# A change to a kernel

A Trainium2 kernel in raw Bass. Each change is traced through the code before it is run; then its result is given, and at the end why.

## The inputs

From the reference program:

~~~python
kernel_name = 'mk_adaln_attn_ffn_d2_seqx_r8_929da6'
~~~

The reference program's inputs, by name, type and shape:

~~~text
x: float32 [4, 256, 256]
fside_BxSxS_0: float32 [4, 256, 256]
cond_512: float32 [4, 64]
L0_cond_w: float32 [256]
L0_cond_u: float32 [256]
L0_attn_w_qkv: float32 [256, 768]
L0_attn_w_o: float32 [256, 256]
L0_attn_dw1: float32 [256, 1, 4, 128]
L0_attn_qkw: float32 [1, 4, 128, 4, 16]
L0_attn_dd_w: float32 [256, 1, 64]
L0_cond2_w: float32 [256]
L0_cond2_u: float32 [256]
L0_ffn_router_w: float32 [16, 256]
L0_ffn_w_gate: float32 [16, 256, 176]
L0_ffn_w_up: float32 [16, 256, 176]
L0_ffn_w_down: float32 [16, 176, 256]
L0_ffn_sh_gate: float32 [256, 704]
L0_ffn_sh_up: float32 [256, 704]
L0_ffn_sh_down: float32 [704, 256]
L0_ffn_sh_gate_w: float32 [256, 1]
L1_cond_w: float32 [256]
L1_cond_u: float32 [256]
L1_attn_wq: float32 [256, 256]
L1_attn_wk: float32 [256, 64]
L1_attn_wv: float32 [256, 64]
L1_attn_wo: float32 [256, 256]
L1_cond2_w: float32 [256]
L1_cond2_u: float32 [256]
L1_ffn_W1: float32 [8, 256, 512]
L1_ffn_b1: float32 [8, 512]
L1_ffn_W2: float32 [8, 512, 512]
L1_ffn_b2: float32 [8, 512]
L1_ffn_W3: float32 [8, 512, 256]
L1_ffn_b3: float32 [8, 256]
L1_ffn_Wg: float32 [256, 8]
L1_ffn_bg: float32 [8]
~~~

## The kernel

This version passes the check below. Parts that the changes do not touch are left out, as marked.

~~~python
from contextlib import ExitStack
import concourse.bass as bass
from concourse import mybir
import numpy as np
F32 = mybir.dt.float32
BF16 = mybir.dt.bfloat16
F16 = mybir.dt.float16
U32 = mybir.dt.uint32
ALU = mybir.AluOpType
ACT = mybir.ActivationFunctionType
X = mybir.AxisListType.X
P = 128
B, T, C = 4, 256, 256
NT = B * T
CT = C // P
TT = T // P
BANK = 512
N0, HD0 = 16, 16
# ... lines 19 to 58 left out
LATE = 4 * B - FIRST_LATE
# ... lines 60 to 66 stand in the diff
MASKED = -1.0e30
class Steps:
    def __init__(self, eng, own):
        self.eng, self.own, self.n = eng, own, 0
        self.last = None
    def __call__(self, ins):
        ins.then_inc(self.own, 1)
        self.n += 1
        self.last = (self.own, self.n)
    def tell(self, ins, sem, value):
        ins.then_inc(sem, 1)
        self.last = (sem, value)
    def settle(self):
        self.eng.wait_ge(*self.last)
def spread(ap, axis, n):
    shape = list(ap.shape)
    return ap.unsqueeze(axis).broadcast_to(shape[:axis] + [n] + shape[axis:])
def build(nc, d, out, slots0, made0, slots, split1, made1):
    ctx = ExitStack()
    with ctx:
        def sb(name, *shape, dt=F32):
            return ctx.enter_context(nc.sbuf_tensor(name, [P, *shape], dt))
        def sem(name):
            return ctx.enter_context(nc.semaphore(name))
# ... lines 91 to 99 left out
        ident = sb("ident", P)
# ... lines 101 to 105 left out
        xc = sb("xc", CT, T)
# ... lines 107 to 110 left out
        arena = sb("arena", ARENA)
        at = [0]
        def cut(*shape, dt=F32, of=None):
            of = arena if of is None else of
            n = int(np.prod(shape)) // (2 if dt == F16 else 1)
            a = of[:, at[0]:at[0] + n]
            at[0] += n
            assert at[0] <= of.shape[1]
            if dt != F32:
                a = a.bitcast(dt)
            if len(shape) > 1:
                names = "abcdef"[:len(shape)]
                a = a.rearrange(f"p ({' '.join(names)}) -> p {' '.join(names)}",
                                **dict(zip(names, shape)))
            return a
        at[0] = 0
        wqkv, dw1, qkw, ddw, wo0 = cut(CT, 3 * C), cut(CT, 512), cut(4, 64), cut(CT, 64), cut(CT, C)
        qk, v0 = cut(TT, 2, C), cut(TT, C)
        dd, mixw, sq, ms = cut(TT, 64), cut(TT, 4, 4, N0), cut(TT * 4, 2, N0), cut(TT * 4, 2)
        hid = cut(4, T)
        qs_at = at[0]
# ... lines 132 to 149 stand in the diff
        consts = CT * 384 + CT * C + 2 * TT * 4 + CT * E1 + E1 + C + 2 * E1 + 1 + 2 * TILES + 2 * TAU
# ... lines 151 to 204 left out
        before, begin = cut1(2, E1 + 1), cut1(2, E1 + 1)
# ... lines 206 to 221 left out
        ps = ctx.enter_context(nc.psum_tensor("ps", [P, 8, BANK], F32))
        ld = {n: sem(f"loaded_{n}") for n in ("cond", "first", "x", "attn0", "moe0", "shared", "attn1", "moe1")}
        dve_own, act_own, pool_own = sem("dve_own"), sem("act_own"), sem("pool_own")
        c_dve, c_act = sem("cond_dve"), sem("cond_act")
        euk_in, euk_out = sem("euk_in"), sem("euk_out")
        sums_in, sums_out = sem("cond_sums_in"), sem("cond_sums_out")
        sig_ready, xc_ready = sem("sig_ready"), sem("xc_ready")
        projected, evac_a, evac_d = sem("projected"), sem("evacuated_act"), sem("evacuated_dve")
        mix_ready, norm_in, norm_out = sem("mix_ready"), sem("norm_in"), sem("norm_out")
        s_ready, s_read = sem("scores_ready"), sem("scores_read")
        second_ready = sem("second_rank_scaled")
# ... lines 233 to 239 stand in the diff
        blank0, sel0_ready, ranks0_pe = sem("slots0_blanked"), sem("selection0_ready"), sem("ranks0_ready")
# ... lines 241 to 278 left out
        def turned(u):
# ... lines 280 to 288 stand in the diff
            return (6 if tau < SHD_EARLY else 0) + tau // 2
# ... lines 290 to 294 left out
        def _(sp):
            def load(dst, src, s):
                sp.dma_start(dst, src).then_inc(s, 16)
# ... lines 298 to 316 left out
            for e in range(E1 + 2):
                sp.dma_start(slots[e * REGION:(e + 1) * REGION].rearrange("(a r) c -> r a c", r=P),
                             spread(d["blank"], 1, REGION // P)).then_inc(slots_blank, 16)
            for e in range(E0 + 1):
                sp.dma_start(slots0[e * REGION:(e + 1) * REGION].rearrange("(a r) c -> r a c", r=P),
                             spread(d["blank0"], 1, REGION // P)).then_inc(blank0, 16)
# ... lines 323 to 439 left out
        def _(pool):
# ... lines 441 to 444 left out
            def sum_slice(n, early=False):
                pool.wait_ge(sums_in, n + 1)
                st(pool.tensor_tensor(den[:], den[:], backd[:], ALU.add))
                st(pool.tensor_tensor(num[:], num[:], backn[:], ALU.add))
                st.settle()
                if not early:
                    st(pool.tensor_tensor(den[:], den[:], euk[:], ALU.add))
                st.tell(pool.tensor_tensor(num[:], num[:], euv[:], ALU.add), sums_out, n + 1)
# ... lines 453 to 455 left out
            st.tell(pool.tensor_tensor(num[:], num[:], euv[:], ALU.add), sums_out, 1)
# ... lines 457 to 464 stand in the diff
            for k in range(K0):
# ... lines 466 to 505 left out
        def _(act):
# ... lines 507 to 510 left out
            act.activation(small[:, 24:32], small[:, 16:24], ACT.Exp, scale=-1.0).then_inc(c_act, 1)
            act.wait_ge(c_dve, 1)
            act.activation(small[:, 4:8], small[:, 0:4], ACT.Tanh, scale=0.5).then_inc(c_act, 1)
            act.wait_ge(c_dve, 2)
            act.activation(ek[:, :, 0:T], ek[:, :, 0:T], ACT.Exp).then_inc(c_act, 1)
            def exp_slice(n):
                act.wait_ge(euk_in, n + 1)
                act.activation(euk[:], euk[:], ACT.Exp).then_inc(euk_out, 1)
            exp_slice(0)
            def sigmoid_batch(b):
                if b:
                    act.wait_ge(xc_ready, b)
# ... lines 523 to 544 stand in the diff
                    act.activation(ks[:, tt, :, 0], k, ACT.Copy).then_inc(evac_a, 1)
                if b == 0:
                    sigmoid_batch(1)
# ... lines 548 to 553 stand in the diff
                act.activation(rankkT[:, 1], ps[:, 5, 0:384], ACT.Copy).then_inc(evac_a, 1)
# ... lines 555 to 566 left out
                def second_rank(n):
                    if n >= 2:
                        act.wait_ge(lmax, b * N0 + n - 1)
                    for tt, cols in enumerate((slice(0, P), slice(P, 384))):
                        ins = act.activation(second[:, n % 2, cols], rankq[:, 1, cols], ACT.Copy,
                                             scale=mixw[:, tt, 0, 3, n:n + 1])
                    ins.then_inc(second_ready, 1)
                def normalise(n):
                    act.wait_ge(r_ready, b * N0 + n + 1)
                    for tt, cols in enumerate((slice(0, P), slice(P, 384))):
                        ins = act.activation(prob[:, n % 3, cols], prob[:, n % 3, cols], ACT.Copy,
                                             scale=rinv[:, n % 2, tt:tt + 1])
                    ins.then_inc(p_norm, 1)
                def turn_out(n):
                    act.wait_ge(t_ready, b * N0 + n + 1)
# ... lines 582 to 596 stand in the diff
                for p in range(N0 // 2 + 1):
                    pair = (2 * p, 2 * p + 1)
# ... lines 599 to 605 stand in the diff
                    for n in pair:
                        if n + 2 < N0:
                            second_rank(n + 2)
# ... lines 609 to 628 stand in the diff
            gate0(slice(0, DONE0), B - 1)
            outputs_turned(B - 1)
            gate0(slice(DONE0, NT), B)
            act.wait_ge(route_dve, 2)
            act.activation(pr0, pr0, ACT.Exp).then_inc(route_act, 1)
            act.activation(sg0, lg0[:, :, E0], ACT.Tanh, scale=0.5).then_inc(route_act, 1)
            for q in range(TAU // 2):
                act.wait_ge(turned0, q + 1)
                act.activation(rows0[:, 0, 2 * q:2 * q + 2, 0:C], ps[:, 2 + q].rearrange("p (a c) -> p a c", c=C),
                               ACT.Copy).then_inc(rows0_ready, 1)
            for q in range(TAU // 2):
                act.activation(rows0[:, 1, 2 * q:2 * q + 2, 0:C], ps[:, 2 + q].rearrange("p (a c) -> p a c", c=C),
                               ACT.Copy).then_inc(rows0_ready, 1)
# ... lines 642 to 651 left out
            def shared_out(q):
                act.wait_ge(shdown_pe, 2 * q + 2)
                for half in range(2):
                    tau = 2 * q + half
                    ins = act.activation(sum0[:, tau], ps[:, shared_down_bank(tau), half * C:(half + 1) * C], ACT.Copy,
                                         scale=sg0[:, tau:tau + 1])
# ... lines 658 to 669 left out
            def mid_out(j):
# ... lines 671 to 673 left out
                act.activation(midT0[0:HALF0, j % 2].rearrange("p k n -> p (k n)"), ps[0:HALF0, 4 + j % 2, 0:2 * P],
                               ACT.Copy).then_inc(midT0_ready, 1)
# ... lines 676 to 686 left out
            def sigmoid1(b):
                cols = slice(b * T, (b + 1) * T)
                act.wait_ge(x0_done, b + 1)
                act.activation(hT[:, :, cols], xT[:, :, cols], ACT.Tanh, scale=0.5).then_inc(sig1_ready, 1)
            def exps1(i, k):
# ... lines 692 to 695 left out
                act.activation(probT1[:, u % 4], ps[:, 2:4], ACT.Exp, scale=HD1 ** -0.5).then_inc(exp1_done, 1)
            def stacks_out(b, half):
                act.wait_ge(turn1_pe, 2 * b + half + 1)
                act.activation(kT1[:, b % 2, half], ps[:, 7].bitcast(F16)[:, 0:T], ACT.Copy)
                act.activation(qT1[:, b % 2, half].rearrange("p r t -> p (r t)"), ps[:, 6].bitcast(F16),
                               ACT.Copy).then_inc(turn1_read, 1)
# ... lines 702 to 781 left out
            def rows_weighed(j):
# ... lines 783 to 785 left out
                for half in range(SIZES[j]):
                    u = UNIT0[j] + half
                    act.wait_ge(y1_ready, u + 1)
                    act.activation(ytok[:, j % MADE, half], ps[:, 4 + u % 2, 0:C], ACT.Copy,
                                   scale=wslot[:, j % 4, half:half + 1]).then_inc(y1_read, 1)
# ... lines 791 to 803 left out
        def _(dve):
# ... lines 805 to 824 left out
            def slice_steps(n, nth, early=False, first=False):
# ... lines 826 to 839 left out
                def backward(back, src):
                    for c in range(CT):
                        last = (b + 1) * T - 1
# ... lines 843 to 851 left out
                def early_sums():
                    dve.wait_ge(*done["own"])
# ... lines 854 to 908 left out
            def condition_batch(b, which, count):
                dve.wait_ge(sig_ready, count)
                st.tell(dve.scalar_tensor_tensor(xc[:], sig[:], 1.0, fac[:, which, :, bass.ds(b * T, T)], ALU.add, ALU.mult),
                        xc_ready, count)
            dve.wait_ge(ld["x"], 48)
            cs(dve.tensor_scalar(ek[:, :, T:], kT[:, :, T:], 30.0, None, ALU.min))
            dve.wait_ge(c_act, 4)
# ... lines 916 to 924 stand in the diff
                st.tell(dve.scalar_tensor_tensor(hT[:, :, cols], hT[:, :, cols], 1.0, fac[:, which, :, cols], ALU.add, ALU.mult),
                        h_ready, done)
            own_terms = [(i, c, cols) for i, cols in ((2, slice(T, NT)), (3, slice(0, NT))) for c in range(CT)]
# ... lines 928 to 938 stand in the diff
                    q, k = heads(qk[:, tt, 0]), heads(qk[:, tt, 1])
                    dve.wait_ge(evac_a, b * EVA0 + 4 + 3 * tt)
                    st(dve.scalar_tensor_tensor(qs[:, tt, :, 0], spread(dd[:, tt, 0:16], 2, HD0), 1.0, q,
                                                ALU.add, ALU.mult))
                    st.tell(dve.tensor_tensor(ks[:, tt, :, 1], k, spread(dd[:, tt, 16:32], 2, HD0), ALU.mult),
                            stacked, b * 4 + tt + 1)
# ... lines 945 to 964 stand in the diff
                st.settle()
                for tt in range(TT):
                    q, k = heads(qk[:, tt, 0]), heads(qk[:, tt, 1])
                    st(dve.tensor_tensor(qw[:, tt].rearrange("p i (n h) -> p i n h", h=HD0), spread(q, 1, 2),
                                         spread(mixw[:, tt, 0, 0:2], 3, HD0), ALU.mult))
                    st.tell(dve.tensor_tensor(kw[:, tt].rearrange("p i (n h) -> p i n h", h=HD0), spread(k, 1, 2),
                                              spread(mixw[:, tt, 1, 0:2], 3, HD0), ALU.mult),
                            stacked, b * 4 + tt + 3)
                for at, u in enumerate(TURNED_DVE):
# ... lines 974 to 1002 stand in the diff
                    s = n % 2
                    dve.wait_ge(s_ready, b * N0 + n + 1)
# ... lines 1005 to 1031 left out
                    st.tell(ins, h_done, b * N0 + n + 1)
# ... lines 1033 to 1105 stand in the diff
            own_term_bounded(2)
            def below_maximum(lg, pr, mx, told):
                n = pr.shape[2]
                st(dve.tensor_reduce(mx, lg[:, :, 0:n], X, ALU.max))
# ... lines 1110 to 1258 left out
            def residual0(b):
                dve.wait_ge(yt_pe, b + 1)
                here = xT[:, :, b * T:(b + 1) * T]
# ... lines 1262 to 1319 left out
            def normalise(i):
# ... lines 1321 to 1326 left out
                for tt in range(TT):
                    o = ps[:, 6 + tt].rearrange("p (r g c) -> p r g c", g=4, c=32)[:, :, :, 0:HD1]
                    scale = rin[:, tt * 16:(tt + 1) * 16].rearrange("p (r g) -> p r g", g=4)
# ... lines 1330 to 1335 left out
            def residual1(b):
                dve.wait_ge(wo1_pe, b + 1)
                here = xT[:, :, b * T:(b + 1) * T]
# ... lines 1339 to 1400 left out
            first, middle, last = slice(0, HEAD), slice(HEAD, HEAD + TT), slice(HEAD + TT, TAU)
# ... lines 1402 to 1538 left out
            for q in range(TAU // 2):
                both, here = planes[:, 2 * q:2 * q + 2], base[:, 2 * q:2 * q + 2]
# ... lines 1541 to 1543 left out
                st.tell(dve.tensor_tensor(here, here, both[:, :, 0], ALU.add), out_summed, q + 1)
        @block.tensor
        def _(pe):
            def mm(o, l, r, start=True, stop=True, shared=False):
# ... lines 1548 to 1608 stand in the diff
                    for g in range(4):
                        ins = pe.transpose(ps[:, turned_at(u), g * P:(g + 1) * P], src[:, g * P:(g + 1) * P], ident[:])
                    ins.then_inc(projected, 1)
                def scores(p):
                    pair = (2 * p, 2 * p + 1)
                    if p:
                        pe.wait_ge(s_read, b * N0 + 2 * p)
# ... lines 1616 to 1623 left out
                pe.wait_ge(evac_a, b * EVA0 + 13)
                scores(0)
                pe.wait_ge(evac_a, b * EVA0 + 16)
                for i in range(2):
# ... lines 1628 to 1631 left out
                    ins.then_inc(projected, 1)
                pe.wait_ge(evac_d, b * EVD0 + 5)
                for i in range(2):
# ... lines 1635 to 1638 left out
                    ins.then_inc(projected, 1)
                def second_terms(p):
                    for n in (2 * p, 2 * p + 1):
                        pe.wait_ge(dg_pre, b * N0 + n + 1)
# ... lines 1643 to 1646 left out
                        ins.then_inc(s_ready, 1)
# ... lines 1648 to 1655 left out
                def values(p):
# ... lines 1657 to 1660 left out
                    vals = vs.rearrange("p t n e h -> p t n (e h)")
                    for s in range(TT):
                        for n in pair:
                            at = n // 4 % 2 * T
# ... lines 1665 to 1737 stand in the diff
                for tau in taus:
# ... lines 1739 to 1835 left out
            def results_turned(b):
# ... lines 1837 to 1840 left out
                for m in range(CT):
                    for half in range(TT):
                        tau = 2 * b + half
                        terms = (results0(tau % G0N)[:, 0], results0(tau % G0N)[:, 1], sum0[:, tau])
# ... lines 1845 to 2155 left out
        "wqkv": tiles(a["L0_attn_w_qkv"]), "dw1": tiles(a["L0_attn_dw1"].reshape(C, 512)),
        "qkw": np.ascontiguousarray(a["L0_attn_qkw"][0].reshape(4, P, 64).transpose(1, 0, 2)),
        "ddw": tiles(a["L0_attn_dd_w"][:, 0]), "wo0": tiles(a["L0_attn_w_o"].T),
# ... lines 2159 to 2193 left out
~~~

## The check

Each version is built for the chip and then run in the instruction-level simulator with its race detector on. The run must end, and the outputs must be finite and agree with the reference within bounds. A version can fail by a data race, a semaphore race, a deadlock, NaN or inf, wrong values, a read of memory that it has not written, or a refusal by the build. The simulator fills memory that was never written with NaN and refuses most reads of bytes that still belong to an earlier tile. The race detector takes semaphore waits and drains, with what follows from them, as order. Queue order serves between TensorE's matmuls and transposes, except in the row-tile case below; on another engine it does not order a compute instruction's write after an earlier compute instruction's read, whatever the distance. It also counts as data races, when nothing orders them, two engines on one PSUM bank and 32-partition quadrant, reads included; two matmuls from different row tiles of one tiling mode into one bank and quadrant; and two Pool instructions in which different Q7 cores both read or both write the same 16 partitions, the cores being counted from each operand's start partition. A wait on an engine's compute instruction covers its earlier compute instructions. Most reads of SBUF or PSUM bytes last written under another tensor's name are refused, padding included.

## Change 1, to the kernel above

~~~diff
--- before.py
+++ after.py
@@ -60,7 +60,7 @@
 DONE0 = (B - 1) * T
 HEAD = TAU // 2
 EARLY = FIRST_LATE + 1
-PROJ0, EVA0, EVD0, TAIL0 = 21, 18, 7, 9
+PROJ0, EVA0, EVD0, TAIL0, TAILD0 = 21, 18, 7, 6, 4
 TURNS = [(0, 0), (0, 1), (0, 4), (1, 0), (1, 1), (1, 4), (0, 2), (0, 3), (1, 2), (1, 3)]
 TURNED_ACT, TURNED_DVE = (0, 1, 2, 3, 4, 5, 6, 8), (7, 9)
 CAUSAL = [(0, 0), (1, 0), (1, 1)]
@@ -132,18 +132,17 @@
         qs, ks = cut(TT, N0, 2, HD0), cut(TT, N0, 2, HD0)
         owT = arena[:, qs_at:qs_at + 4 * T].rearrange("p (g t) -> p g t", g=4)
         qw, kw = cut(TT, 2, C), cut(TT, 2, C)
-        vs, vk = cut(TT, N0, 2, HD0), cut(TT, 2, C)
+        vs, fold, fold_tmp = cut(TT, N0, 2, HD0), cut(TT, N0, N0), cut(TT, N0, N0)
         qsT, ksT, qkT = cut(4, T), cut(4, T), cut(2 * CT, T)
         qT, kTb = qkT[:, 0:CT], qkT[:, CT:]
         qwT, kwT = cut(2 * CT, T), cut(2 * CT, T)
         rankq, rankkT = cut(2, 384), cut(2, 384)
-        diag_pre, diag_post = cut(4, TT * 2, P), cut(4, TT * 2, P)
+        diag_pre, folded = cut(4, TT * 2, P), cut(4, TT, C)
         logit, prob, probT = cut(2, 384), cut(3, 384), cut(2, 384)
         nmax, rsum, rinv = cut(2, 2), cut(2, 2), cut(2, 2)
-        mixq, mixk = cut(2, 384), cut(2 * 384)
-        mixqT, mixkT = cut(2, 384), cut(2, 384)
+        mixq, mixqT = cut(2, 384), cut(2, 384)
         second = mixqT
-        o_tok, o_tmp, oT = cut(TT, C), cut(TT, C), cut(CT, T)
+        o_tok, o_tmp, oT = cut(TT, C), cut(2, TT, C), cut(CT, T)
         at[0] = 0
         hT = cut(CT, NT)
         hT_words = at[0]
@@ -233,7 +232,7 @@
         lmax, p_exp, p_norm, r_ready = sem("logits_max"), sem("probs_exp"), sem("probs_normed"), sem("rinv_ready")
         h_done = sem("mixed_queries")
         t_ready, t_read, pv_done = sem("probsT_ready"), sem("probsT_read"), sem("pv_done")
-        dg_pre, dg_post = sem("diag_pre_ready"), sem("diag_post_ready")
+        dg_pre, folded_ready = sem("diag_pre_ready"), sem("folded_values_ready")
         tail_pe, tail_dve, tail_act = sem("tail_pe"), sem("tail_dve"), sem("tail_act")
         x_done = sem("residual_done")
         h_ready, route_pe, route_dve, route_act = sem("h_ready"), sem("route_pe"), sem("route_dve"), sem("route_act")
@@ -280,9 +279,15 @@
             tt, kind = TURNS[u]
             return (qsT, ksT, qwT, kwT, qkT)[kind][:, :, tt * P:(tt + 1) * P]
         def turned_at(u):
-            return {8: 2, 9: 4}.get(u, u)
+            return (0, 7, 5, 3, 1, 2, 4, 6, 3, 7)[u]
         def turned_bank(u):
             return ps[:, turned_at(u)].rearrange("p (g t) -> p g t", g=4)
+        def hidden_bank(h):
+            return (7, 1)[h]
+        def qk_bank(tt):
+            return (0, 3)[tt]
+        def value_bank(tt):
+            return (7, 1)[tt]
         def scores_bank(i, k):
             return 2 * (k % 2) if i == 0 else 0
         def shared_down_bank(tau):
@@ -457,8 +462,9 @@
             for b in range(B):
                 pool.wait_ge(norm_in, b + 1)
                 pool.tensor_tensor(ms, ms, spread(small[:, 40:42], 1, TT * 4), ALU.pow).then_inc(norm_out, 1)
-                for n in range(2):
-                    sum_slice(2 * b + 1 + n)
+                for n in range(2 * b if b else 1, 2 * b + 2):
+                    sum_slice(n)
+            sum_slice(2 * B)
             pool.wait_ge(blank0, 16 * (E0 + 1))
             pool.wait_ge(slots0_ready, 1)
             pool.wait_ge(rows0_ready, TAU)
@@ -523,22 +529,24 @@
                 act.activation(sig[:], xT[:, :, bass.ds(b * T, T)], ACT.Tanh, scale=0.5).then_inc(sig_ready, 1)
             act.wait_ge(ld["x"], 48)
             def outputs_turned(b):
-                act.wait_ge(tail_pe, b * TAIL0 + 8)
-                act.activation(oT.rearrange("p a t -> p (a t)"), ps[:, 3], ACT.Copy).then_inc(tail_act, 1)
+                act.wait_ge(tail_pe, b * TAIL0 + 5)
+                act.activation(oT.rearrange("p a t -> p (a t)"), ps[:, 2], ACT.Copy).then_inc(tail_act, 1)
             sigmoid_batch(0)
             act.wait_ge(c_dve, 8)
             act.activation(ek[:, :, T:], ek[:, :, T:], ACT.Exp).then_inc(c_act, 1)
-            for b in range(B):
+            def hidden_out(b):
                 for h in range(2):
                     act.wait_ge(projected, b * PROJ0 + 1 + h)
-                    act.activation(hid[:, 2 * h:2 * h + 2].rearrange("p c t -> p (c t)"), ps[:, 6 + h],
+                    act.activation(hid[:, 2 * h:2 * h + 2].rearrange("p c t -> p (c t)"), ps[:, hidden_bank(h)],
                                    ACT.Gelu_apprx_tanh).then_inc(evac_a, 1)
-                if b:
-                    outputs_turned(b - 1)
+            hidden_out(0)
+            for b in range(B):
                 for tt in range(TT):
-                    act.wait_ge(projected, b * PROJ0 + 4 + 3 * tt)
-                    act.activation(v0[:, tt], ps[:, 1 + 2 * tt, 0:C], ACT.Copy).then_inc(evac_a, 1)
-                    act.activation(dd[:, tt], ps[:, 1 + 2 * tt, C:C + 64], ACT.Tanh).then_inc(evac_a, 1)
+                    if b and tt:
+                        outputs_turned(b - 1)
+                    act.wait_ge(projected, b * PROJ0 + 5 + 2 * tt)
+                    act.activation(v0[:, tt], ps[:, value_bank(tt), 0:C], ACT.Copy).then_inc(evac_a, 1)
+                    act.activation(dd[:, tt], ps[:, value_bank(tt), C:C + 64], ACT.Tanh).then_inc(evac_a, 1)
                     act.wait_ge(evac_d, b * EVD0 + 1 + 2 * tt)
                     q, k = (qk[:, tt, n].rearrange("p (n h) -> p n h", h=HD0) for n in range(2))
                     act.activation(qs[:, tt, :, 1], q, ACT.Copy)
@@ -548,6 +556,17 @@
                 for u in TURNED_ACT:
                     act.wait_ge(projected, b * PROJ0 + 8 + u)
                     act.activation(turned(u), turned_bank(u), ACT.Copy).then_inc(evac_a, 1)
+                def diagonals_pre(n):
+                    if n >= 4:
+                        act.wait_ge(s_ready, b * N0 + n - 3)
+                    for tt in range(TT):
+                        for i in range(2):
+                            ins = act.activation(diag_pre[:, n % 4, 2 * tt + i], ident[:], ACT.Copy,
+                                                 scale=mixw[:, tt, 1, 2 + i, n:n + 1])
+                    ins.then_inc(dg_pre, 1)
+                act.wait_ge(mix_ready, b + 1)
+                for n in range(2):
+                    diagonals_pre(n)
                 act.wait_ge(projected, b * PROJ0 + 19)
                 act.activation(rankq[:, 1], ps[:, 3, 0:384], ACT.Copy).then_inc(evac_a, 1)
                 act.wait_ge(projected, b * PROJ0 + 21)
@@ -582,15 +601,6 @@
                     if n >= 2:
                         act.wait_ge(pv_done, b * N0 + n - 1)
                     act.activation(probT[:, n % 2], ps[:, 2 + n % 2, 0:384], ACT.Copy).then_inc(t_read, 1)
-                def diagonals_post(n):
-                    if n >= 4:
-                        act.wait_ge(pv_done, b * N0 + n - 3)
-                    for tt in range(TT):
-                        for i in range(2):
-                            ins = act.activation(diag_post[:, n % 4, 2 * tt + i], ident[:], ACT.Copy,
-                                                 scale=mixw[:, tt, 3, i, n:n + 1])
-                    ins.then_inc(dg_post, 1)
-                act.wait_ge(mix_ready, b + 1)
                 act.wait_ge(evac_a, b * EVA0 + 17)
                 second_rank(0)
                 second_rank(1)
@@ -599,7 +609,8 @@
                     if p:
                         turn_out(2 * p - 2)
                         turn_out(2 * p - 1)
-                        diagonals_post(2 * p - 1)
+                    if 2 * p + 2 < N0:
+                        diagonals_pre(2 * p + 2)
                     for n in pair:
                         if n < N0:
                             exps(n)
@@ -609,20 +620,19 @@
                     for n in pair:
                         if n < N0:
                             normalise(n)
-                            if n % 2 == 0:
-                                diagonals_post(n)
+                            if n % 2 == 0 and n + 3 < N0:
+                                diagonals_pre(n + 3)
                     if p == 1:
                         exp_slice(2 * b + 1)
+                exp_slice(2 * b + 2)
+                if 0 < b < B - 1:
+                    hidden_out(b + 1)
                 act.wait_ge(pv_done, b * N0 + N0)
-                act.activation(mixk[:, 0:256], ps[:, 6, 0:256], ACT.Copy).then_inc(tail_act, 1)
-                act.activation(mixk[:, 256:768], ps[:, 7], ACT.Copy).then_inc(tail_act, 1)
                 act.activation(owT.rearrange("p (a g) t -> p a (g t)", a=2), ps[:, 4:6], ACT.Copy).then_inc(tail_act, 1)
-                for i in range(2):
-                    act.wait_ge(tail_pe, b * TAIL0 + 3 + i)
-                    act.activation(mixkT[:, i], ps[:, 2 + i, 0:384], ACT.Copy).then_inc(tail_act, 1)
-                exp_slice(2 * b + 2)
                 if b + 2 < B:
                     sigmoid_batch(b + 2)
+                if b == 0:
+                    hidden_out(1)
             def gate0(cols, done):
                 act.wait_ge(x_done, done)
                 act.activation(hT[:, :, cols], xT[:, :, cols], ACT.Tanh, scale=0.5).then_inc(route_act, 1)
@@ -916,9 +926,9 @@
             st(dve.tensor_tensor(ekv[:, :, T:], ek[:, :, T:], kT[:, :, T:], ALU.mult))
             split = []
             def residual_first(b):
-                dve.wait_ge(tail_pe, b * TAIL0 + 9)
+                dve.wait_ge(tail_pe, b * TAIL0 + 6)
                 here = xT[:, :, b * T:(b + 1) * T]
-                st.tell(dve.tensor_tensor(here, here, ps[:, 7].rearrange("p (m t) -> p m t", m=CT), ALU.add),
+                st.tell(dve.tensor_tensor(here, here, ps[:, 4].rearrange("p (m t) -> p m t", m=CT), ALU.add),
                         x_done, b + 1)
             def condition_rows(which, cols, act_done, done):
                 dve.wait_ge(route_act, act_done)
@@ -928,11 +938,12 @@
             def own_term_bounded(n):
                 i, c, cols = own_terms[n]
                 return dve.tensor_scalar(fac[:, i, c, cols], kT[:, c, cols], wu[:, 1, i, c:c + 1], 30.0, ALU.add, ALU.min)
+            st(dve.memset(vs[:, :, :, 1], 0.0))
             for b in range(B):
                 def scaled_qk(tt, event):
                     dve.wait_ge(projected, b * PROJ0 + 3 + 3 * tt)
-                    st(dve.tensor_scalar(qk[:, tt, 0], ps[:, 2 * tt, 0:C], HD0 ** -0.5, None, ALU.mult))
-                    st.tell(dve.tensor_copy(qk[:, tt, 1], ps[:, 2 * tt, C:]), evac_d, b * EVD0 + event)
+                    st(dve.tensor_scalar(qk[:, tt, 0], ps[:, qk_bank(tt), 0:C], HD0 ** -0.5, None, ALU.mult))
+                    st.tell(dve.tensor_copy(qk[:, tt, 1], ps[:, qk_bank(tt), C:]), evac_d, b * EVD0 + event)
                 def heads(ap):
                     return ap.rearrange("p (n h) -> p n h", h=HD0)
                 def stack_heads(tt):
@@ -945,20 +956,22 @@
                 scaled_qk(0, 1)
                 st.settle()
                 stack_heads(0)
+                dve.wait_ge(projected, b * PROJ0 + 4)
+                flat = mixw.rearrange("p t c i m -> p (t c) i m")
+                st.tell(dve.tensor_copy(mixw.rearrange("p t c i m -> p (t c i m)"), ps[:, 6]), evac_d, b * EVD0 + 2)
+                st.settle()
+                st(dve.tensor_tensor(sq, flat[:, :, 0:2], flat[:, :, 0:2], ALU.mult))
+                st.settle()
+                st(dve.tensor_reduce(ms, sq, X, ALU.add))
+                st.settle()
+                st.tell(dve.tensor_scalar(ms, ms, 1.0 / N0, 1e-6, ALU.mult, ALU.add), norm_in, b + 1)
+                for step in split[3:4]:
+                    step()
+                scaled_qk(1, 3)
+                st.settle()
+                stack_heads(1)
                 if b:
                     residual_first(b - 1)
-                dve.wait_ge(projected, b * PROJ0 + 5)
-                flat = mixw.rearrange("p t c i m -> p (t c) i m")
-                st.tell(dve.tensor_copy(mixw.rearrange("p t c i m -> p (t c i m)"), ps[:, 6]), evac_d, b * EVD0 + 2)
-                st.settle()
-                st(dve.tensor_tensor(sq, flat[:, :, 0:2], flat[:, :, 0:2], ALU.mult))
-                st.settle()
-                st(dve.tensor_reduce(ms, sq, X, ALU.add))
-                st.settle()
-                st.tell(dve.tensor_scalar(ms, ms, 1.0 / N0, 1e-6, ALU.mult, ALU.add), norm_in, b + 1)
-                scaled_qk(1, 3)
-                st.settle()
-                stack_heads(1)
                 dve.wait_ge(norm_out, b + 1)
                 st.tell(dve.tensor_tensor(flat[:, :, 0:2], flat[:, :, 0:2], spread(ms, 3, N0), ALU.mult),
                         mix_ready, b + 1)
@@ -974,29 +987,30 @@
                     dve.wait_ge(projected, b * PROJ0 + 8 + u)
                     st.tell(dve.tensor_copy(turned(u), turned_bank(u)), evac_d, b * EVD0 + 4 + at)
                 for tt in range(TT):
-                    v = heads(v0[:, tt])
-                    st(dve.tensor_copy(vs[:, tt, :, 0], v))
-                    st(dve.tensor_tensor(vs[:, tt, :, 1], v, spread(dd[:, tt, 48:64], 2, HD0), ALU.mult))
-                    ins = dve.tensor_tensor(vk[:, tt].rearrange("p i (n h) -> p i n h", h=HD0), spread(v, 1, 2),
-                                            spread(mixw[:, tt, 3, 2:4], 3, HD0), ALU.mult)
+                    ins = dve.tensor_copy(vs[:, tt, :, 0], heads(v0[:, tt]))
                     if tt:
                         st.tell(ins, values_ready, b + 1)
                     else:
                         st(ins)
+                for i, part in enumerate((fold, fold_tmp)):
+                    st(dve.tensor_tensor(part, spread(mixw[:, :, 3, i], 3, N0), spread(mixw[:, :, 3, 2 + i], 2, N0), ALU.mult))
                 dve.wait_ge(projected, b * PROJ0 + 18)
                 st.tell(dve.tensor_copy(rankq[:, 0], ps[:, 2, 0:384]), evac_d, b * EVD0 + 6)
-                def diagonals_pre(n):
+                st.settle()
+                st(dve.tensor_tensor(fold, fold, fold_tmp, ALU.add))
+                for step in split[4:6]:
+                    step()
+                st.settle()
+                own_head = fold.rearrange("p t m n -> p t (m n)")[:, :, 0::N0 + 1]
+                st(dve.tensor_tensor(own_head, own_head, dd[:, :, 48:64], ALU.add))
+                def fold_values(n):
                     if n >= 4:
-                        dve.wait_ge(s_ready, b * N0 + n - 3)
-                    dve.tensor_tensor(diag_pre[:, n % 4].rearrange("p (t i) j -> p t i j", t=TT),
-                                      spread(spread(ident[:], 1, 2), 1, TT), spread(mixw[:, :, 1, 2:4, n], 3, P),
-                                      ALU.mult).then_inc(dg_pre, 1)
-                for n in range(2):
-                    diagonals_pre(n)
+                        dve.wait_ge(pv_done, b * N0 + n - 3)
+                    dve.tensor_tensor(folded[:, n % 4].rearrange("p t (n h) -> p t n h", h=HD0),
+                                      v0.rearrange("p t (n h) -> p t n h", h=HD0), spread(fold[:, :, n], 3, HD0),
+                                      ALU.mult).then_inc(folded_ready, 1)
                 dve.wait_ge(projected, b * PROJ0 + 20)
                 st.tell(dve.tensor_copy(rankkT[:, 0], ps[:, 4, 0:384]), evac_d, b * EVD0 + 7)
-                for step in split[6:8]:
-                    step()
                 st.settle()
                 tiles = (slice(0, P), slice(P, 384))
                 def first_rank(n):
@@ -1033,73 +1047,73 @@
                 def invert(n):
                     dve.wait_ge(p_exp, b * N0 + n + 1)
                     st.tell(dve.reciprocal(rinv[:, n % 2], rsum[:, n % 2]), r_ready, b * N0 + n + 1)
-                own = slice_steps(2 * b + 1, 2 * b + 1)
-                extra = {0: split[8:12] + own[0:1], 1: own[1:2], 2: own[2:3], 3: own[3:4], 4: own[4:5], 5: own[5:6],
-                         7: own[6:9]}
+                own, following = slice_steps(2 * b + 1, 2 * b + 1), slice_steps(2 * b + 2, 2 * b + 2)
+                extra = {0: split[6:12] + own[0:1], 1: own[1:2], 2: own[2:3], 3: own[3:4], 4: own[4:5], 5: own[5:6],
+                         7: own[6:9] + following[0:1]}
                 for p in range(N0 // 2 + 1):
                     if p < N0 // 2:
                         first_rank(2 * p)
-                        if p and 2 * p + 2 < N0:
-                            diagonals_pre(2 * p + 2)
+                        if p:
+                            fold_values(2 * p)
                         dve.wait_ge(s_read, b * N0 + 2 * p + 1)
                         first_rank(2 * p + 1)
                         maximum(2 * p)
                         dve.wait_ge(s_read, b * N0 + 2 * p + 2)
-                    if p == N0 // 2:
+                    if p == N0 // 2 and b == 0:
                         for step in own[9:12]:
                             step()
-                        if b + 1 < B:
-                            condition_batch(b + 1, 0, b + 2)
+                        condition_batch(1, 0, 2)
                     if p:
                         mix(2 * p - 2)
                     else:
-                        diagonals_pre(2)
+                        fold_values(0)
                     if p < N0 // 2:
                         maximum(2 * p + 1)
                         invert(2 * p)
                     if p:
                         mix(2 * p - 1)
                     else:
-                        diagonals_pre(3)
+                        fold_values(1)
                     if p < N0 // 2:
                         invert(2 * p + 1)
-                    if p and 2 * p + 3 < N0:
-                        diagonals_pre(2 * p + 3)
+                    if 0 < p < N0 // 2:
+                        fold_values(2 * p + 1)
                     for step in extra.get(p, []):
                         step()
+                    if p == 3 and 0 < b < B - 1:
+                        condition_batch(b + 1, 0, b + 2)
+                late_own = own[9:12] if b else []
+                for step in late_own[0:1]:
+                    step()
                 for i in range(2):
                     dve.wait_ge(tail_pe, b * TAIL0 + 1 + i)
-                    st.tell(dve.tensor_copy(mixqT[:, i], ps[:, i, 0:384]), tail_dve, b * 3 + 1 + i)
-                split = slice_steps(2 * b + 2, 2 * b + 2)
-                for step in split[0:4]:
+                    st.tell(dve.tensor_copy(mixqT[:, i], ps[:, 2 + i, 0:384]), tail_dve, b * TAILD0 + 1 + i)
+                for step in late_own[1:] + following[1:2]:
                     step()
-                dve.wait_ge(tail_pe, b * TAIL0 + 6)
-                made = [ps[:, 4 + tt].rearrange("p (n e h) -> p e n h", e=2, h=HD0) for tt in range(TT)]
+                dve.wait_ge(tail_pe, b * TAIL0 + 3)
                 for tt in range(TT):
-                    st(dve.scalar_tensor_tensor(heads(o_tok[:, tt]), spread(dd[:, tt, 32:48], 2, HD0), 1.0,
-                                                made[tt][:, 0], ALU.add, ALU.mult))
+                    turned_own = ps[:, 4 + tt].rearrange("p (n e h) -> p e n h", e=2, h=HD0)[:, 0]
+                    st(dve.scalar_tensor_tensor(heads(o_tok[:, tt]), spread(dd[:, tt, 32:48], 2, HD0), 1.0, turned_own,
+                                                ALU.add, ALU.mult))
+                st.settle()
+                flat_o = o_tok.rearrange("p t c -> p (t c)")
+                st.tell(dve.tensor_tensor(flat_o, flat_o, ps[:, 6], ALU.add), tail_dve, b * TAILD0 + 3)
+                for step in following[2:3]:
+                    step()
+                dve.wait_ge(tail_pe, b * TAIL0 + 4)
                 for i in range(2):
-                    for tt in range(TT):
-                        st(dve.tensor_tensor(heads(o_tmp[:, tt]), heads(ps[:, tt, i * C:(i + 1) * C]),
-                                             spread(mixw[:, tt, 2, 2 + i], 2, HD0), ALU.mult))
-                    st.settle()
-                    for tt in range(TT):
-                        st(dve.tensor_tensor(o_tok[:, tt], o_tok[:, tt], o_tmp[:, tt], ALU.add))
-                    st.settle()
-                for tt in range(TT):
-                    st(dve.tensor_tensor(heads(o_tok[:, tt]), heads(o_tok[:, tt]), made[tt][:, 1], ALU.add))
-                st.settle()
-                dve.wait_ge(tail_pe, b * TAIL0 + 7)
-                for tt in range(TT):
-                    ins = dve.tensor_tensor(o_tok[:, tt], o_tok[:, tt], ps[:, 2, tt * C:(tt + 1) * C], ALU.add)
-                    if tt:
-                        st.tell(ins, tail_dve, b * 3 + 3)
-                    else:
-                        st(ins)
+                    st(dve.tensor_tensor(o_tmp[:, i].rearrange("p t (n h) -> p t n h", h=HD0),
+                                         ps[:, 2:4, i * C:(i + 1) * C].rearrange("p t (n h) -> p t n h", h=HD0),
+                                         spread(mixw[:, :, 2, 2 + i], 3, HD0), ALU.mult))
+                st.settle()
+                st(dve.tensor_tensor(o_tok, o_tok, o_tmp[:, 0], ALU.add))
+                st.settle()
+                st.tell(dve.tensor_tensor(o_tok, o_tok, o_tmp[:, 1], ALU.add), tail_dve, b * TAILD0 + 4)
+                split = following
                 if b == B - 1:
                     condition_rows(1, slice(0, DONE0), 1, 1)
-                for step in split[4:6]:
-                    step()
+                    for step in split[3:6]:
+                        step()
             own_term_bounded(0)
             own_term_bounded(1)
             residual_first(B - 1)
@@ -1548,61 +1562,59 @@
                 return pe.matmul(o, l, r, start=start, stop=stop, skip_group_check=shared)
             pe.wait_ge(ld["x"], 48)
             pe.wait_ge(ld["attn0"], 128)
-            def hidden0(b):
-                if b == 0:
+            def hidden_first():
+                for k in range(CT):
+                    if k == 0:
+                        pe.wait_ge(c_dve, 7)
+                    else:
+                        pe.wait_ge(xc_ready, 1)
+                    for c in range(4):
+                        ins = mm(ps[:, hidden_bank(c // 2), (c % 2) * T:(c % 2 + 1) * T], dw1[:, k, c * P:(c + 1) * P],
+                                 xc[:, k], k + c % 2 == 0, k == CT - 1, True)
+                        if k and c % 2:
+                            ins.then_inc(projected, 1)
+            def hidden0(b, h):
+                pe.wait_ge(xc_ready, b + 1)
+                if h:
+                    pe.wait_ge(s_read, b * N0)
+                for c in (2 * h, 2 * h + 1):
                     for k in range(CT):
-                        if k == 0:
-                            pe.wait_ge(c_dve, 7)
-                        else:
-                            pe.wait_ge(xc_ready, 1)
-                        for c in range(4):
-                            ins = mm(ps[:, 6 + c // 2, (c % 2) * T:(c % 2 + 1) * T], dw1[:, k, c * P:(c + 1) * P],
-                                     xc[:, k], k + c % 2 == 0, k == CT - 1, True)
-                            if k and c % 2:
-                                ins.then_inc(projected, 1)
-                    return
-                pe.wait_ge(xc_ready, b + 1)
-                pe.wait_ge(tail_act, (b - 1) * 6 + 2)
-                for c in range(4):
+                        ins = mm(ps[:, hidden_bank(h), (c % 2) * T:(c % 2 + 1) * T], dw1[:, k, c * P:(c + 1) * P],
+                                 xc[:, k], k == 0, k == CT - 1)
+                ins.then_inc(projected, 1)
+            def queries_keys(b, tt):
+                for k in range(CT):
+                    ins = mm(ps[:, qk_bank(tt)], xc[:, k, tt * P:(tt + 1) * P], wqkv[:, k, 0:2 * C], k == 0, k == CT - 1)
+                ins.then_inc(projected, 1)
+            def values_gates(b, tt):
+                for o, w in ((ps[:, value_bank(tt), 0:C], wqkv[:, :, 2 * C:]), (ps[:, value_bank(tt), C:C + 64], ddw)):
                     for k in range(CT):
-                        ins = mm(ps[:, 6 + c // 2, (c % 2) * T:(c % 2 + 1) * T], dw1[:, k, c * P:(c + 1) * P],
-                                 xc[:, k], k == 0, k == CT - 1)
-                    if c % 2:
-                        ins.then_inc(projected, 1)
-            def tokens0(b, tt):
-                tok = slice(tt * P, (tt + 1) * P)
-                for o, w in ((ps[:, 2 * tt], wqkv[:, :, 0:2 * C]), (ps[:, 2 * tt + 1, 0:C], wqkv[:, :, 2 * C:]),
-                             (ps[:, 2 * tt + 1, C:C + 64], ddw)):
-                    for k in range(CT):
-                        ins = mm(o, xc[:, k, tok], w[:, k], k == 0, k == CT - 1)
-                    if w is not ddw and w.shape[2] == C:
-                        continue
-                    ins.then_inc(projected, 1)
+                        ins = mm(o, xc[:, k, tt * P:(tt + 1) * P], w[:, k], k == 0, k == CT - 1)
+                ins.then_inc(projected, 1)
             def mixing0(b):
                 pe.wait_ge(evac_a, b * EVA0 + 2)
+                if b:
+                    pe.wait_ge(tail_dve, (b - 1) * TAILD0 + 3)
                 for t2 in range(TT):
                     for c in range(4):
                         ins = mm(ps[:, 6, t2 * 256 + c * 64:t2 * 256 + (c + 1) * 64],
                                  hid[:, c, t2 * P:(t2 + 1) * P], qkw[:, c])
                 ins.then_inc(projected, 1)
+            hidden_first()
+            queries_keys(0, 0)
+            mixing0(0)
+            values_gates(0, 0)
+            queries_keys(0, 1)
+            values_gates(0, 1)
             for b in range(B):
-                if b == 0:
-                    hidden0(b)
-                    tokens0(b, 0)
-                mixing0(b)
-                tokens0(b, 1)
                 for u in range(10):
                     tt, kind = TURNS[u]
                     if u in (0, 3, 6, 8):
                         pe.wait_ge(stacked, b * 4 + 1 + (0, 3, 6, 8).index(u))
                     if u in (0, 3):
                         pe.wait_ge(evac_a, b * EVA0 + 5 + u)
-                    if u == 2:
-                        pe.wait_ge(evac_d, b * EVD0 + 3)
                     if u == 8:
-                        pe.wait_ge(evac_a, b * EVA0 + 11)
-                    if u == 9:
-                        pe.wait_ge(evac_a, b * EVA0 + 13)
+                        pe.wait_ge(evac_a, b * EVA0 + 12)
                     src = (qs[:, tt].rearrange("p n e h -> p (n e h)"), ks[:, tt].rearrange("p n e h -> p (n e h)"),
                            qw[:, tt].rearrange("p i c -> p (i c)"), kw[:, tt].rearrange("p i c -> p (i c)"),
                            qk[:, tt].rearrange("p i c -> p (i c)"))[kind]
@@ -1665,73 +1677,69 @@
                             o = ps[32 * (n % 4):32 * (n % 4) + 32, 4 + n // 8, at + s * P:at + T]
                             mm(o, vals[:, s, n], probT[:, n % 2, 2 * s * P:(2 + s) * P], s == 0, s == 1, True)
                     for n in pair:
-                        pe.wait_ge(dg_post, b * N0 + n + 1)
+                        pe.wait_ge(folded_ready, b * N0 + n + 1)
                         pT = probT[:, n % 2]
-                        d0 = diag_post[:, n % 4, 0:2].rearrange("p i j -> p (i j)")
-                        d1 = diag_post[:, n % 4, 2:4].rearrange("p i j -> p (i j)")
                         last = n == N0 - 1
-                        mm(ps[:, 6, 0:256], pT[:, 0:P], d0, n == 0, last, True)
-                        mm(ps[:, 7, 0:256], pT[:, P:2 * P], d0, n == 0, last, True)
-                        mm(ps[:, 7, 256:512], pT[:, 2 * P:], d1, False, last, True).then_inc(pv_done, 1)
+                        mm(ps[:, 6, 0:C], pT[:, 0:P], folded[:, n % 4, 0], n == 0, last, True)
+                        mm(ps[:, 6, C:], pT[:, P:2 * P], folded[:, n % 4, 0], False, False, True)
+                        mm(ps[:, 6, C:], pT[:, 2 * P:], folded[:, n % 4, 1], False, last, True).then_inc(pv_done, 1)
                 pe.wait_ge(evac_a, b * EVA0 + 18)
                 pe.wait_ge(evac_d, b * EVD0 + 7)
+                early = 0 < b < B - 1
                 for p in range(N0 // 2 + 1):
                     if p < N0 // 2:
                         second_terms(p)
+                    elif early:
+                        hidden0(b + 1, 1)
                     if p:
                         turn(2 * p - 2)
                         turn(2 * p - 1)
                     if p + 1 < N0 // 2:
                         scores(p + 1)
+                    elif p < N0 // 2 and early:
+                        hidden0(b + 1, 0)
                     if p:
                         values(p - 1)
+                if b == 0:
+                    hidden0(1, 0)
+                    hidden0(1, 1)
                 pe.wait_ge(h_done, b * N0 + N0)
                 pe.wait_ge(s_read, b * N0 + N0)
                 for i in range(2):
                     for blk in range(3):
-                        ins = pe.transpose(ps[:, i, blk * P:(blk + 1) * P], mixq[:, i, blk * P:(blk + 1) * P], ident[:])
+                        ins = pe.transpose(ps[:, 2 + i, blk * P:(blk + 1) * P], mixq[:, i, blk * P:(blk + 1) * P], ident[:])
                     ins.then_inc(tail_pe, 1)
-                pe.wait_ge(tail_act, b * 6 + 2)
-                for i in range(2):
-                    for blk in range(3):
-                        src = (0, 256, 512)[blk] + i * P
-                        ins = pe.transpose(ps[:, 2 + i, blk * P:(blk + 1) * P], mixk[:, src:src + P], ident[:])
-                    ins.then_inc(tail_pe, 1)
-                pe.wait_ge(tail_act, b * 6 + 3)
+                if b + 1 < B:
+                    queries_keys(b + 1, 0)
+                pe.wait_ge(tail_act, b * 2 + 1)
                 for tt in range(TT):
                     for g in range(4):
-                        pe.transpose(ps[:, 4 + tt, g * P:(g + 1) * P], owT[:, g, tt * P:(tt + 1) * P], ident[:])
-                pe.wait_ge(tail_dve, b * 3 + 2)
+                        ins = pe.transpose(ps[:, 4 + tt, g * P:(g + 1) * P], owT[:, g, tt * P:(tt + 1) * P], ident[:])
+                ins.then_inc(tail_pe, 1)
+                pe.wait_ge(tail_dve, b * TAILD0 + 2)
                 for tt in range(TT):
                     for i in range(2):
                         for s in range(tt + 1):
                             blk = tt + s
-                            ins = mm(ps[:, tt, i * C:(i + 1) * C], mixqT[:, i, blk * P:(blk + 1) * P], v0[:, s],
+                            ins = mm(ps[:, 2 + tt, i * C:(i + 1) * C], mixqT[:, i, blk * P:(blk + 1) * P], v0[:, s],
                                      s == 0, s == tt)
-                    ins.then_inc(tail_pe, 1)
-                pe.wait_ge(tail_act, b * 6 + 5)
-                for tt in range(TT):
-                    terms = [(i, s) for i in range(2) for s in range(tt + 1)]
-                    for j, (i, s) in enumerate(terms):
-                        blk = tt + s
-                        ins = mm(ps[:, 2, tt * C:(tt + 1) * C], mixkT[:, i, blk * P:(blk + 1) * P], vk[:, s, i],
-                                 j == 0, j == len(terms) - 1)
                 ins.then_inc(tail_pe, 1)
                 if b + 1 < B:
-                    hidden0(b + 1)
-                pe.wait_ge(tail_dve, b * 3 + 3)
+                    mixing0(b + 1)
+                    values_gates(b + 1, 0)
+                pe.wait_ge(tail_dve, b * TAILD0 + 4)
                 for k in range(CT):
                     for tt in range(TT):
-                        ins = pe.transpose(ps[:, 3, (k * TT + tt) * P:(k * TT + tt + 1) * P],
+                        ins = pe.transpose(ps[:, 2, (k * TT + tt) * P:(k * TT + tt + 1) * P],
                                            o_tok[:, tt, k * P:(k + 1) * P], ident[:])
                 ins.then_inc(tail_pe, 1)
                 if b + 1 < B:
-                    tokens0(b + 1, 0)
-                    pe.wait_ge(evac_a, (b + 1) * EVA0 + 2)
-                pe.wait_ge(tail_act, b * 6 + 6)
+                    queries_keys(b + 1, 1)
+                    values_gates(b + 1, 1)
+                pe.wait_ge(tail_act, b * 2 + 2)
                 for m in range(CT):
                     for k in range(CT):
-                        ins = mm(ps[:, 7, m * T:(m + 1) * T], wo0[:, k, m * P:(m + 1) * P], oT[:, k], k == 0, k == CT - 1)
+                        ins = mm(ps[:, 4, m * T:(m + 1) * T], wo0[:, k, m * P:(m + 1) * P], oT[:, k], k == 0, k == CT - 1)
                 ins.then_inc(tail_pe, 1)
             def route(w, n, conditioned, taus, bank=0):
                 pe.wait_ge(h_ready, conditioned)
~~~

### Trace

1. Hunks in order.
 - Constants: TAIL0 9→6, TAILD0=4 new.
 - Arena: vk, diag_post, mixk, mixkT go; fold, fold_tmp, folded arrive; o_tmp doubles.
 - Semaphores: dg_post → folded_ready.
 - Banks: turned_at remapped; hidden_bank (7,1), qk_bank (0,3), value_bank (7,1).
 - Pool: sums 1; 2,3; 4,5; 6,7; then 8.
 - ACT: oT from bank 2, hidden_out hoisted, outputs_turned at tt=1, diagonals_pre moved in, diagonals_post out, exp_slice(2b+2) earlier, tail_act 2 per batch.
 - DVE: residual from bank 4 and later, vs memset, fold build, fold_values, condition_batch earlier, new tail.
 - PE: projection split and order, folded products in bank 6, tail in banks 2..6.

2. Space. vk 1024 words against fold+fold_tmp 2·512=1024; diag_post 2048 against folded 4·2·256=2048. mixk and mixkT free 1536, o_tmp adds 512. The net is −1024 words, so the arena assert is safer. qs_at does not move.

3. projected. Per batch: hidden 1,2; queries_keys(0) 3; mixing 4; values_gates(0) 5; queries_keys(1) 6; values_gates(1) 7; turns 8..17; ranks 18..21. Waits `3 + 3 * tt` give 3,6; mixing 4; `5 + 2 * tt` gives 5,7. For b=1, hidden0(2,0) comes at p=7 and hidden0(2,1) at p=8, in order. Batch 1's hidden follows the b=0 loop. Counts agree with 21.

4. Other counts. evac_a: hidden 1,2; tt=0 3..5; tt=1 6..8; turns 9..16; ranks 17,18. hidden_out(b+1) runs after 18 of batch b. tail_pe: 1,2 mixq, 3 owT, 4 products, 5 o_tok, 6 wo0. tail_dve: 1,2, 3 after `ps[:, 6]`, 4 after the last add. tail_act: owT 1, oT 2. evac_d order stays 1..7.

5. Turn banks: are earlier contents read? u=0 (bank 0) waits stacked 1, after scaled_qk(0). u=1 (bank 7) follows evac_a 5, past the dd read. u=2 bank 5: read before tail_dve 3. u=3 (bank 3) waits stacked 2; u=4 (bank 1) follows evac_a 8; u=5 (bank 2) follows tail_act 2. u=6 (bank 4) waits stacked 3, which DVE tells after residual_first. u=7 (bank 6) follows the mixw copy. u=8 reuses bank 3: u=3 is evac_a 12, the very wait. u=9 reuses bank 7: u=1 is 10. Scores(0) wait 13 = u=4, bank 1. Ranks wait 16 = u=8, bank 3. All hold.

6. Tail banks. Bank 0 for queries_keys(b+1,0) follows `s_read, b * N0 + N0`. hidden0(.,1) in bank 1 waits `s_read, b * N0` with the next b, so 16 scores read. Mixing in bank 6 waits `(b - 1) * TAILD0 + 3`, after the o_tok add. Bank 3 for queries_keys(.,1) and bank 2 for o_tok turns follow tail_dve 4. wo0 in bank 4 follows the same, after the owT readings. No two-engine overlap in a bank appears, which is the rule the Trainium skill's PSUM page gives.

7. Does qs of b+1 overwrite owT before its transposes, now that projected 3 precedes them? stack_heads(0) also waits `evac_a, b * EVA0 + 4`, which needs projected 5, issued after those transposes; DVE itself waited tail_pe 3. ACT's qs half follows projected 5. Closed.

8. Bank 6 accumulation. At n=0 only the first matmul has start; it clears bits over the whole bank. The next two have start False: the second overwrites C:, the third adds. Later n add everywhere. By the skill's first_mm rule this gives both query tiles correctly.

9. Algebra. Old: Σ_i Σ_n P_n w[3,i,n] v_m w[3,2+i,m], plus P_m v_m dd[48+m]. New fold[t,n,m] is exactly that sum over i; `0::N0 + 1` picks 0,17..255, 16 diagonal entries, for dd 48:64. folded uses fold[:,:,n] spread over h. vs half 1 is zero and turned_own takes half 0. The result matches.

10. fold ordering. Both parts precede the rankq tell and settle; the add is followed by settle; own_head by the rankkT tell and settle, before fold_values(0). Slots: n≥4 waits pv_done n−3. At the next batch DVE has waited tail_pe, past every values call. v0 was covered by evac_a 4 and 7. The memset precedes values_ready, so PE's wait covers it.

11. Deadlock in the head loop? ACT writes diagonals 0,1 first, then p=0: 2,3; p=1: 4,5; p=6: 14,15. second_terms(1) needs dg_pre 4, given after normalise(0), which depends only on second_terms(0). fold_values: p=0 0,1; p=1 2,3; p=7 14,15. fold_values(4) waits pv_done 1; first_rank(4) already required second_terms(2), issued after values(0), which needs folded 1,2. No ring.

12. Tail ring? ACT outputs_turned(b−1) sits after tt=0 of batch b. tt=0 needs projected 5 and evac_d 1; PE reaches projected 5 on tail_dve 3 alone. Then o_tok turns on tail_dve 4, and projected 6,7 need no ACT. PE then waits tail_act 2, already granted. residual_first follows stack_heads(1), needing evac_a 7. Closed. sigmoid_batch(2) waits xc_ready 2, told at DVE p=8 of b=0; sigmoid_batch(3) waits 3, told at p=3 of b=1.

13. xc is rewritten at p=3 for b=1,2. Its last readers, projected 7, precede the turns that DVE waited for. mixw is recopied after projected 4 of b+1; that implies evac_a 2, after ACT's diagonals and second_rank; DVE's o_tmp reads are settled. Closed.

14. Slices. Pool's sum 2 now follows norm_in 2; DVE tells norm_in before split[3:]. following[0] runs before own[9:12], and condition_batch(b+1) at p=3 relies on slice 2b or earlier. The step bodies and slice map are left out. The b==0 branch, which still finishes slice 1 first, is consistent with batches 1,2,3 needing slices 1,2,3: slices 2 and 3 are complete by p=0 of b=1 and of b=2 respectively. Whether following[0] guards euk from Pool rests on unseen lines.

15. After the last batch the residual reads bank 4 instead of 7. Later PE writes to bank 4 lie in left-out lines, so nothing there is settled.

16. Forecast. Printed counts, banks and slots close. The riskiest visible new access is qs over owT, closed by `dve.wait_ge(evac_a, b * EVA0 + 4 + 3 * tt)`. The residual doubt is a race in left-out lines: slice step 0 or a late bank 4 write. A pass is expected.

Verdict before the run: it passes the check (chance of passing: 73 in 100).

### Result

The version passed the check. It also gave the right result on a Trainium2 chip.

## Why change 1 passed

A near version failed with a data race:

~~~text
RaceCondition: Single-core race (core 0)
READ(arena) without proper synchronization with prior op WRITE(arena) which is DVE instruction #57, but this READ is only synchronized with DVE instructions through #52.
Prior Instruction I-5308 : DVE TensorTensor out=[dt.float32@arena_set+12048:[[31200, 128], [1, 512]]] in=[dt.float32@arena_set+5312:[[31200, 128], [256, 2], [1, 16], [0, 16]], dt.float32@arena_set+5344:[[31200, 128], [256, 2], [0, 16], [1, 16]]] op=AluOpType.mult  update:S[dve_own]++1
[cut]
~~~

From that version to this one (the hunks that bear on the fault; 8 others are left out):

~~~diff
--- before.py
+++ after.py
@@ -996,4 +997,5 @@
                 dve.wait_ge(projected, b * PROJ0 + 18)
                 st.tell(dve.tensor_copy(rankq[:, 0], ps[:, 2, 0:384]), evac_d, b * EVD0 + 6)
+                st.settle()
                 st(dve.tensor_tensor(fold, fold, fold_tmp, ALU.add))
                 for step in split[4:6]:
~~~

The easiest place to break is the build of `fold`. DVE writes `fold` and `fold_tmp` by two products and then reads both in `dve.tensor_tensor(fold, fold, fold_tmp, ALU.add)`, with only a wait on PE's `projected` and the rankq copy between. The `st.settle()` after that copy waits for its `evac_d` event, and a wait on an engine's compute instruction covers its earlier compute instructions, so both products have finished.

The near version lacks that line. Its message names a DVE mult writing 512 words at `arena_set+12048`. Adding up the cuts gives `vs` ending, and `fold` starting, at word 12048; the input at 5312 is `mixw` (5120) plus 3·64, so this is the i = 0 product. The reader is cut from the message; among the printed lines it can only be the add, since every later reader of `fold` stands behind the next `st.settle()`. It is synchronized only through DVE instruction #52 while the product is #57.

The deciding rule is in the check's text, which takes waits and drains as order, and in the Trainium skill's VectorE page, where the DRAIN does not make a same-engine read-after-write safe. The next `st.settle()` then covers the add before `own_head`, and the one after rankkT covers `own_head` before `fold_values`. Bank, count and slot waits also close as printed. The near version was not run on a chip.

The trace in hindsight. The forecast was right. Step 10 decided it, closing the `fold` reads by "the rankq tell and settle", the line the near version lacks. Step 12 is false twice. "PE reaches projected 5 on tail_dve 3 alone": `mixing0` also waits `evac_a, b * EVA0 + 2`, from `hidden_out`, issued earlier on ACT, so no ring follows. "tail_act 2, already granted": nothing printed makes it granted beforehand; `outputs_turned` gives it after tail_pe 5. Step 14 (slice bodies) and step 15 (later bank 4 writes) rested on left-out lines; the pass settles both for the checker, and the chip result was right. Step 16 ranked qs over owT as riskiest, rather than `fold`.

To carry over. When a change adds a chain of VectorE instructions on fresh buffers, check that a wait or an explicit drain covering the producers stands before each consumer; another compute instruction between them does not satisfy the race detector.
